# A change to a kernel

A Trainium2 kernel in raw Bass. Each change is traced through the code before it is run; then its result is given, and at the end why.

## The inputs

From the reference program:

~~~python
kernel_name = 'mk_gps_d2_gnn_r16_c71a63'
~~~

The reference program's inputs, by name, type and shape:

~~~text
x: float32 [625, 512]
src: int32 [20000]
dst: int32 [20000]
edge_weight: float32 [20000]
L0_gnn_weight: float32 [512, 512]
L0_mix_Wq: float32 [512, 512]
L0_mix_bq: float32 [512]
L0_mix_Wk: float32 [512, 512]
L0_mix_bk: float32 [512]
L0_mix_Wv: float32 [512, 512]
L0_mix_bv: float32 [512]
L0_mix_Wp: float32 [512, 512]
L0_mix_bp: float32 [512]
L0_ffn_ln1_g: float32 [512]
L0_ffn_ln1_b: float32 [512]
L0_ffn_Wq: float32 [512, 512]
L0_ffn_bq: float32 [512]
L0_ffn_Wk: float32 [512, 512]
L0_ffn_bk: float32 [512]
L0_ffn_Wv: float32 [512, 512]
L0_ffn_bv: float32 [512]
L0_ffn_Wo: float32 [512, 512]
L0_ffn_bo: float32 [512]
L0_ffn_gate_W: float32 [512, 8]
L0_ffn_gate_b: float32 [8]
L0_ffn_W1: float32 [8, 512, 2048]
L0_ffn_b1: float32 [8, 2048]
L0_ffn_W2: float32 [8, 2048, 512]
L0_ffn_b2: float32 [8, 512]
L1_gnn_Wq: float32 [2, 512, 512]
L1_gnn_bq: float32 [2, 512]
L1_gnn_Wk: float32 [2, 512, 512]
L1_gnn_Wv: float32 [2, 512, 512]
L1_gnn_Wo: float32 [2, 512, 512]
L1_gnn_bo: float32 [2, 512]
L1_gnn_W1: float32 [2, 128, 512]
L1_gnn_b1: float32 [2, 128]
L1_gnn_W2: float32 [2, 512, 128]
L1_gnn_b2: float32 [2, 512]
L1_gnn_g1: float32 [2, 512]
L1_gnn_beta1: float32 [2, 512]
L1_gnn_g2: float32 [2, 512]
L1_gnn_beta2: float32 [2, 512]
L1_gnn_ln_g: float32 [512]
L1_gnn_ln_b: float32 [512]
L1_mix_qkv_weight: float32 [1536, 512]
L1_mix_proj_weight: float32 [512, 512]
L1_mix_proj_bias: float32 [512]
L1_ffn_Wg: float32 [512, 8]
L1_ffn_W1: float32 [8, 512, 128]
L1_ffn_b1: float32 [8, 128]
L1_ffn_W2: float32 [8, 128, 512]
L1_ffn_b2: float32 [8, 512]
~~~

## The kernel

This version passes the check below. Parts that the changes do not touch are left out, as marked.

~~~python
from contextlib import ExitStack
import concourse.bass as bass
from concourse import mybir
F32 = mybir.dt.float32
BF16 = mybir.dt.bfloat16
FP16 = mybir.dt.float16
I32 = mybir.dt.int32
U32 = mybir.dt.uint32
F32R = mybir.dt.float32r
ALU = mybir.AluOpType
ACT = mybir.ActivationFunctionType
AX = mybir.AxisListType.X
N = 625
D = 512
P = 128
KC = D // P
NC = 5
NP = N // NC
EDGES = 20000
ET = EDGES // NP
GT = 6
KG = -(-ET // GT)
TP = ET + GT - 1
DW = 32
NW = -(-N // DW)
SW = N + 3
EX = 8
FF = 2048
FC = FF // P
TT = 64
MAXT = (N + EX * (TT - 1)) // TT
# ... lines 32 to 35 left out
ASCALE = HD ** -0.5
# ... lines 37 to 42 left out
COLS = {}
_n = 0
for _name, _w in [("mix_bq", 4), ("ln1_g", 4), ("ln1_b", 4), ("ffn_bq", 4), ("ffn_bk", 4)] + [
        (f"{v}{l}", w) for l in range(2) for v, w in
        [("bq", 4), ("bo", 4), ("b1", 1), ("b2", 4), ("g1", 4), ("beta1", 4), ("g2", 4), ("beta2", 4)]] + [
        ("moe_b1", EX * FC), ("l1_b1", EX)]:
    COLS[_name] = (_n, _w)
    _n += _w
NCOL = _n
ROWS = {n: i for i, n in enumerate(
    ["mix_bk", "mix_bv", "mix_bp", "ffn_bv", "ffn_bo", "ln1_g", "ln1_b", "ln_g", "ln_b", "proj_b"])}
RING = [("gnnW", "hp"), ("mixWq", "mq"), ("mixWk", "mk"), ("mixWv", "mv"), ("mixWp", "mM"), ("ffnWo", "ao"),
        ("gnnWo0", "wo0"), ("m1k", "nk"), ("m1q", "nq"), ("gnnWo1", "wo1"), ("m1v", "nv"), ("m1p", "nM")]
# ... lines 56 to 62 stand in the diff
    "pb": (3, "a"), "h1b": (13, "v"), "o1": (5, "v"),
}
def staggered(product, turned):
# ... lines 66 to 72 stand in the diff
SLOT = {}
OWNER = {}
COUNT = {s: k for s, (k, _) in STAGES.items()}
_slot = 0
for _o in ORDER:
    if isinstance(_o, int):
        _slot += (_o - _slot) % 8
        continue
    for _s, _i in ([(_o, _i) for _i in range(COUNT[_o])] if isinstance(_o, str) else _o):
        POS[_s, _i] = len(UNIT)
# ... lines 83 to 91 left out
def freed_count(engine, unit):
    return sum(e == engine for e in UNIT[:unit + 1])
def build(nc, ins, out):
    ctx = ExitStack()
    with ctx:
        def sem(name):
            return ctx.enter_context(nc.semaphore(name))
        def sb(name, shape, dt=F32):
            return ctx.enter_context(nc.sbuf_tensor(name, shape, dt))
        xres = sb("xres", [NP, NC, D])
        cnt_adj = sb("cnt_adj", [NP, NC, N])
        ident = sb("ident", [P, P])
# ... lines 104 to 115 left out
        small = sb("small", [P, 688])
        idx = sb("idx", [NP, NC], U32)
        tiles = sb("tiles", [1, 3, EX], I32)
# ... lines 119 to 121 left out
        def at(off, p, *dims):
            n = 1
            for d in dims:
                n *= d
            v = arena[0:p, off:off + n]
            if len(dims) == 2:
                return v.rearrange("p (a b) -> p a b", b=dims[1])
            if len(dims) == 3:
                return v.rearrange("p (a b c) -> p a b c", b=dims[1], c=dims[2])
            return v
        o_ring = 8192
        o_T = o_ring + 2 * KC * D
        o_N = o_T + 3 * KC * N
        o_A = o_N + 3 * NC * D
# ... lines 136 to 138 left out
        N1, N2, N3 = [at(o_N + i * NC * D, NP, NC, D) for i in range(3)]
# ... lines 140 to 148 left out
        oa = [0]
        def take(p, *dims, dt=F32):
            n = 1
            for d in dims:
                n *= d
            w = n if dt in (F32, I32) else (n + 1) // 2
            v = arena[0:p, oa[0]:oa[0] + w]
            oa[0] += w
            assert oa[0] <= AR
            if dt != F32:
                v = v.bitcast(dt)[:, 0:n]
            if len(dims) == 2:
                return v.rearrange("p (a b) -> p a b", b=dims[1])
            if len(dims) == 3:
                return v.rearrange("p (a b c) -> p a b c", b=dims[1], c=dims[2])
            return v
# ... lines 165 to 188 left out
        oa[0] = o_A
# ... lines 190 to 200 left out
        oa[0] = o_A + 640
        fm = take(P, 3, D)
        kv_blocks, k_blocks = take(P, KC, P), take(P, KC, P)
        Q2 = at(o_N + NC * D, P, KC, N)
        Mw = [T3[:, :, 0:D], at(o_A + 6160, P, KC, D)]
        Zs = at(o_N + 2 * NC * D, P, KC, N)
        nvr = at(o_M, NP, NC, D)
        hid = at(o_A, P, N)
        GN = at(o_A + 3600, NP, NC, D)
        EW1 = [at(0, P, KC, FF), at(o_ring + 8192, P, KC, FF)]
        EW2 = [at(o_ring, P, FC, D), at(o_ring + 16384, P, FC, D)]
        o_E = o_ring + 3 * 8192
        xs = at(o_E, TT, D)
        xsT = at(o_E + 1024, P, KC, TT)
        hT = at(o_E + 1280, P, FC, TT)
        hs = at(o_E + 2304, P, FF // 2)
# ... lines 217 to 223 stand in the diff
        pbl = take(NP, 2, NC, P)
        PB = take(P, 2, N)
        hb = take(P, 2, 4, 320)
        h1T = at(o_T + KC * N, P, EX, N)
        psum = ctx.enter_context(nc.psum_tensor("psum", [P, 8 * 512], F32))
        def bank(b, p, w, off=0):
            return psum[0:p, 512 * b + off:512 * b + off + w]
        xs_dram = nc.dram_tensor("token_rows", [(MAXT + 2) * TT, D], F32, kind="Internal").ap()
        ys_dram = nc.dram_tensor("expert_rows", [MAXT * TT, D], F32, kind="Internal").ap()
        unit_full, freed_a, freed_v = sem("unit_full"), sem("freed_a"), sem("freed_v")
        ld_edges, ld_const, ld_rows = sem("ld_edges"), sem("ld_const"), sem("ld_rows")
        ld_x = sem("ld_x")
        ld_ring = [sem(f"ld_ring{i}") for i in range(2)]
        ld_ff = sem("ld_ff")
        consts = sem("consts")
        dve = sem("dve")
        ln_var, ln_sd, ln_out = sem("ln_var"), sem("ln_sd"), sem("ln_out")
        bn_var, bn_sd, bn_out = sem("bn_var"), sem("bn_sd"), sem("bn_out")
        win_ready, win_turned = sem("win_ready"), sem("win_turned")
        range_in, range_turned = sem("range_in"), sem("range_turned")
        range_cols, range_cum = sem("range_cols"), sem("range_cum")
        range_rows, range_ready = sem("range_rows"), sem("range_ready")
        dst_one, dst_parts = sem("dst_one"), sem("dst_parts")
        hot_ready, hot_free = sem("hot_ready"), sem("hot_free")
        win_full, cnt_out = sem("win_full"), sem("cnt_out")
        parts_out, part_sum, wt_out = sem("parts_out"), sem("part_sum"), sem("wt_out")
# ... lines 250 to 255 stand in the diff
        nbq_ready = sem("nbq_ready")
        A = []
        for a in range(3):
            A.append({n: sem(f"att{a}_{n}") for n in (
                "wq", "wk", "wv", "proj", "qk", "vc", "tail", "score", "max", "exp", "sum", "prob", "pT", "pTc",
                "av", "ctx")})
        gates_ready, slots_ready, scattered, zero_rows = (
            sem("gates_ready"), sem("slots_ready"), sem("scattered"), sem("zero_rows"))
        gathered = [sem(f"gathered{c}") for c in range(NC)]
        M = {n: sem(f"moe_{n}") for n in (
            "first0", "first1", "second0", "second1", "xs", "xsT", "xsTv", "h", "hs", "hT", "ha", "y", "yv",
            "st", "done")}
        p_top, pb_l = sem("p_top"), sem("pb_l")
        gl_in, gl_out = sem("gl_in"), sem("gl_out")
        h_in, h_g, h_out = sem("h_in"), sem("h_g"), sem("h_out")
        l1w, b2w = sem("l1w"), sem("b2w")
        x_done, stored = sem("x_done"), sem("stored")
        def full(eng, stage, i):
            eng.wait_ge(unit_full, POS[stage, i % COUNT[stage]] + 1)
        def stage_out(eng, stage, upto=None):
            e = STAGES[stage][1]
            eng.wait_ge(freed_a if e == "a" else freed_v, freed_count(e, POS[stage, (upto or COUNT[stage]) - 1]))
        def unit_bank(stage, i):
            return SLOT[stage, i] % 8
# ... lines 280 to 283 left out
        col = lambda name, i=0: cols[:, COLS[name][0] + i:COLS[name][0] + i + 1]
        row = lambda name: rows[:, ROWS[name], :]
        def window_ranges(engine):
            _, values = nc.values_load_multi_w_load_instructions(bounds[0:1, 0:NW], engines=[engine], min_val=1,
                                                                 max_val=NW * KG * 16384 + 64 * ET + KG)
# ... lines 289 to 293 left out
        def _(sp):
# ... lines 295 to 297 left out
            for p in SPLIT:
                sp.dma_start(xres[p], ins["x"][p]).then_inc(ld_x, 16)
# ... lines 300 to 331 left out
            full(sp, "mkv", -1)
# ... lines 333 to 338 left out
            def second_weights(buf, expert):
                sp.dma_start(EW2[buf], ins["moeW2"][expert]).then_inc(M[f"second{buf}"], 16)
                for q in range(2):
                    sp.dma_start(eb2[buf][q * TT:(q + 1) * TT, :],
                                 ins["moe_b2"][expert, q * (D // 2):(q + 1) * (D // 2)].partition_broadcast(TT)
                                 ).then_inc(M[f"second{buf}"], 16)
            full(sp, "ao", -1)
            second_weights(0, 0)
            full(sp, "gate0", -1)
# ... lines 348 to 353 stand in the diff
                for buf in range(2):
                    end = sp.value_load(tiles[0:1, 1, bass.ds(i * 2 + (buf + 1), 1)], min_val=1, max_val=MAXT)
                    sp.wait_ge(M["h"], end * 2)
                    first_weights(buf, i * 2 + (buf + 2))
                    sp.wait_ge(M["yv"], end + 1)
                    second_weights(buf, i * 2 + (buf + 2))
            for c in range(NC):
                sp.wait_ge(gathered[c], 16)
            def ff_loads(l):
                sp.dma_start(ffW1[:], ins[f"ffW1_{l}"]).then_inc(ld_ff, 16)
                sp.dma_start(ffW2[:], ins[f"ffW2_{l}"]).then_inc(ld_ff, 16)
            def later_loads():
# ... lines 366 to 371 stand in the diff
            def later_loads_2():
                for n in range(8, 11):
                    ring_load(n)
                full(sp, "ffb0", -1)
                ff_loads(1)
            sp.wait_ge(A[1]["proj"], 6 * PAIRS)
            attention_loads(2, "att2", later_loads_2)
            ring_load(11)
            for c in range(NC):
                sp.wait_ge(x_done, c + 1)
                for p in SPLIT:
                    sp.dma_start(out[p, c, :], xres[p, c, :]).then_inc(stored, 16)
            sp.wait_ge(stored, 32 * NC)
        @block.gpsimd
        def _(pool):
            def head_blocks(hd, ready, n):
                blocks = lambda t: t[:].rearrange("p (b d) -> p b d", d=hd)
                pool.affine_select(out=blocks(diag), in_=blocks(onesf), compare_op=ALU.is_gt, fill=0.0, base=1,
                                   pattern=[[-hd, P // hd], [0, hd]], channel_multiplier=1).then_inc(ready, 1)
                pool.wait_ge(ready, n)
                pool.affine_select(out=blocks(diag), in_=blocks(diag), compare_op=ALU.is_gt, fill=0.0, base=hd,
                                   pattern=[[hd, P // hd], [0, hd]], channel_multiplier=-1).then_inc(ready, 1)
            pool.memset(ident[:], 0.0).then_inc(consts, 1)
            pool.memset(onesf[:], 1.0).then_inc(consts, 1)
            pool.wait_ge(consts, 2)
            pool.affine_select(out=ident[:], in_=ident[:], compare_op=ALU.not_equal, fill=1.0, base=0,
                               pattern=[[-1, P]], channel_multiplier=1).then_inc(consts, 1)
            pool.affine_select(out=upper[:], in_=onesf[0:NP, 0:NP], compare_op=ALU.is_gt, fill=0.0, base=0,
                               pattern=[[1, NP]], channel_multiplier=-1).then_inc(consts, 1)
            pool.iota(iota_w[:, :], [[1, NW]], base=0, channel_multiplier=0,
                      allow_small_or_imprecise_dtypes=True).then_inc(consts, 1)
            pool.iota(iota_t[:, 0, :], [[1, ET]], base=1, channel_multiplier=0,
                      allow_small_or_imprecise_dtypes=True).then_inc(consts, 1)
            pool.iota(iota_t[:, 1, :], [[-1, ET]], base=ET, channel_multiplier=0,
                      allow_small_or_imprecise_dtypes=True).then_inc(consts, 1)
            pool.iota(iota_dst[:, :], [[1, DW]], base=0, channel_multiplier=0,
                      allow_small_or_imprecise_dtypes=True).then_inc(consts, 1)
            pool.iota(iota_src[:, :], [[1, SW + 1]], base=0, channel_multiplier=0,
                      allow_small_or_imprecise_dtypes=True).then_inc(consts, 1)
# ... lines 411 to 426 left out
            pool.wait_ge(ln_out, NC)
            pool.wait_ge(ld_rows, 32)
            for c in range(NC):
                pool.tensor_tensor(xres[:, c, :], xres[:, c, :], row("mix_bp"), ALU.add).then_inc(x_bp, 1)
            pool.wait_ge(consts, 16)
            for t in range(MAXT + 2):
                pool.dma_start(xs_dram[t * TT:(t + 1) * TT, :], zero_rows_sb).then_inc(
                    zero_rows if t <= MAXT else M["st"], 16)
                if t < MAXT:
                    pool.dma_start(ys_dram[t * TT:(t + 1) * TT, :], zero_rows_sb).then_inc(zero_rows, 16)
            full(pool, "yT", -1)
            head_blocks(32, diag_small, 1)
            for c in range(NC):
# ... lines 440 to 448 stand in the diff
            pool.wait_ge(idx_ready, 1)
# ... lines 450 to 477 stand in the diff
                    if n:
                        pool.wait_ge(x_biased, c + 1)
                    pool.tensor_tensor(xres[:, c, :], xres[:, c, :], row(name), ALU.add).then_inc(x_biased, 1)
        @block.tensor
        def _(pe):
            def take_bank(stage, i):
                n = bank_owner(stage, i)
                if n is not None:
                    e = UNIT[n]
                    pe.wait_ge(freed_a if e == "a" else freed_v, freed_count(e, n))
                return unit_bank(stage, i)
            def turn_chunk(stage, src, c):
                b = take_bank(stage, c)
                for k in range(KC):
                    mm = pe.transpose(bank(b, P, NP, NP * k), src[:, c, k * P:(k + 1) * P], ident[0:NP, 0:NP])
                mm.then_inc(unit_full, 1)
# ... lines 494 to 499 left out
            def product_chunk(stage, srcT, w, c):
# ... lines 501 to 504 left out
                mm.then_inc(unit_full, 1)
# ... lines 506 to 509 left out
            def product_cols(stage, srcT, n, also=lambda b: None):
                ring_ready(n)
                for m in range(KC):
                    for h, (o, w) in enumerate(HALF):
# ... lines 514 to 518 left out
                        mm.then_inc(unit_full, 1)
# ... lines 520 to 531 left out
            rows_to_cols("xnT0", N1, lambda c: pe.wait_ge(ln_out, c + 1))
# ... lines 533 to 575 left out
            for c in range(NC):
# ... lines 577 to 581 left out
                mm.then_inc(unit_full, 2)
            def key_values(stage, kr, vr):
# ... lines 584 to 588 left out
                mm.then_inc(unit_full, 1)
            def key_sums(stage, kr):
# ... lines 591 to 595 left out
                mm.then_inc(unit_full, 1)
            def denominators(stage, qT):
                for m in range(KC):
                    for h, (o, w) in enumerate(HALF):
                        b = take_bank(stage, 2 * m + h)
                        pe.matmul(bank(b, P, w), k_blocks[:, m, :], qT[:, m, o:o + w],
                                  start=True, stop=True).then_inc(unit_full, 1)
            def folded_weights(stage, n):
                ring_ready(n)
                for m in range(KC):
                    b = take_bank(stage, m)
                    pe.matmul(bank(b, P, D), kv_blocks[:, m, :], ring[n % 2][:, m, :],
                              start=True, stop=True).then_inc(unit_full, 1)
# ... lines 609 to 626 left out
            def turned_when_normal(stage, src, n, c):
                pe.wait_ge(ln_out, n * NC + c + 1)
# ... lines 629 to 745 left out
            turned_when_normal("tT", N3, 2, 1)
            gate_bank = take_bank("gate0", 0)
            stage_out(pe, "tT", 1)
            gate_chunk(gate_bank, T3, gateW, 0)
            product_chunk("ao", T2, ring[5 % 2], 4)
            for c in range(2, NC):
                turned_when_normal("tT", N3, 2, c)
                stage_out(pe, "tT", c)
                gate_chunk(gate_bank, T3, gateW, c - 1)
            stage_out(pe, "tT")
            gate_chunk(gate_bank, T3, gateW, NC - 1).then_inc(unit_full, 1)
            pe.wait_ge(gates_ready, 1)
            b = take_bank("rank", 0)
            onehot = small[0:NP, 640:688]
            pe.matmul(bank(b, NP, EX * (NC + 1)), upper[:], onehot, start=True, stop=False, skip_group_check=True)
            for d in range(1, NC + 1):
# ... lines 762 to 776 stand in the diff
                    b0 = pe.value_load(tiles[0:1, 1, bass.ds(i * 2 + par, 1)], min_val=0, max_val=MAXT - 1)
                    with pe.Fori(0, k) as j:
                        g = b0 + j
                        pe.wait_ge(M[f"first{par}"], i * 16 + 16)
                        pe.wait_ge(M["xsTv"], g + 1)
                        for b in range(2):
                            for k4 in range(KC):
                                for q in range(2):
                                    o = q * (FF // 2) + b * D
                                    mm = pe.matmul(psum[q * TT:(q + 1) * TT, 512 * b:512 * b + D], xsT[:, k4, :],
                                                   EW1[par][:, k4, o:o + D], start=(k4 == 0), stop=(k4 == KC - 1))
                            mm.then_inc(M["h"], 1)
                        for b in range(2):
                            pe.wait_ge(M["hs"], g * 2 + b + 1)
                            for j4 in range(4):
                                mm = pe.transpose(bank(2 + b, P, P, P * j4), hs[:, b * D + j4 * P:b * D + (j4 + 1) * P],
                                                  ident[:, :])
                            mm.then_inc(M["hT"], 1)
                            if b == 0:
                                tile_columns(g + 1)
                        pe.wait_ge(M[f"second{par}"], i * 48 + 48)
                        pe.wait_ge(M["yv"], g + 1)
                        for n in range(FC):
                            b, j4, q_ = n // 8, n // 2 % 4, n % 2
                            f = q_ * (FC // 2) + b * 4 + j4
                            if q_ == 0:
                                pe.wait_ge(M["ha"], g * 8 + n // 2 + 1)
                            for q in range(2):
                                mm = pe.matmul(psum[q * TT:(q + 1) * TT, 4 * 512:4 * 512 + D // 2], hT[:, f, :],
# ... lines 806 to 811 stand in the diff
                def out_unit(n):
                    m, (o, w) = n % KC, PART[n // KC]
                    b = take_bank(f"wo{l}", n)
                    for k in range(KC):
                        mm = pe.matmul(bank(b, P, w), ring[(6 + 3 * l) % 2][:, k, m * P:(m + 1) * P], T3[:, k, o:o + w],
                                       start=(k == 0), stop=(k == KC - 1))
                    mm.then_inc(unit_full, 1)
                def early_out(n, ctx):
# ... lines 820 to 834 left out
                for h, (o, w) in enumerate(HALF):
# ... lines 836 to 838 left out
                    mm.then_inc(unit_full, 1)
                stage_out(pe, f"ffa{l}")
                for m in range(KC):
                    for h, (o, w) in enumerate(HALF):
                        b = take_bank(f"ffb{l}", 2 * m + h)
                        mm = pe.matmul(bank(b, P, w), ffW2[:, m * P:(m + 1) * P], hid[:, o:o + w], start=True, stop=True)
                        mm.then_inc(unit_full, 1)
# ... lines 846 to 859 left out
            for c in range(NC):
# ... lines 861 to 863 left out
                mm.then_inc(unit_full, 1)
# ... lines 865 to 875 left out
            mm.then_inc(unit_full, 1)
            pe.wait_ge(l1w, 32)
            def hidden(stage, first):
                for n in range(COUNT[stage]):
# ... lines 880 to 885 left out
                    mm.then_inc(unit_full, 1)
            hidden("h1a", 0)
            pe.wait_ge(pb_l, 2)
            for w in range(2):
# ... lines 890 to 892 left out
                mm.then_inc(unit_full, 1)
# ... lines 894 to 896 left out
            mm.then_inc(unit_full, 1)
            hidden("h1b", COUNT["h1a"])
            for c in range(NC):
# ... lines 900 to 904 left out
                pe.matmul(bank(b, NP, D), twos[:], b2rows[:], start=False, stop=True).then_inc(unit_full, 1)
        @block.scalar
        def _(act):
            def chunk_view(b):
                return bank(b, P, KC * NP).rearrange("p (k n) -> p k n", k=KC)
            def cols_out(stage, dst):
                for c in range(NC):
                    full(act, stage, c)
                    act.activation(dst[:, :, c * NP:(c + 1) * NP], chunk_view(unit_bank(stage, c)),
                                   ACT.Copy).then_inc(freed_a, 1)
            def rows_out(stage, dst, func=ACT.Copy):
                for c in range(NC):
                    full(act, stage, c)
                    act.activation(dst[:, c, :], bank(unit_bank(stage, c), NP, D), func).then_inc(freed_a, 1)
# ... lines 919 to 924 left out
            def chunk_cols_out(stage, dst, c):
                full(act, stage, c)
                act.activation(dst[:, :, c * NP:(c + 1) * NP], chunk_view(unit_bank(stage, c)),
                               ACT.Copy).then_inc(freed_a, 1)
# ... lines 929 to 931 left out
            for w in range(NW):
# ... lines 933 to 935 left out
                act.activation(cntT[:, :, DW * w:DW * w + n], sums[:, :, 3 * DW:3 * DW + n], ACT.Copy).then_inc(cnt_out, 1)
                if w >= 2:
                    act.wait_ge(wt_out, w - 1)
                act.activation(parts[w % 2], sums[:, :, 0:3 * DW], ACT.Copy).then_inc(parts_out, 1)
# ... lines 940 to 948 left out
            act.wait_ge(zero_rows, 16 * (2 * MAXT + 1))
            act.wait_ge(M["st"], 16)
            def folded_out(stage, dst):
                for m in range(KC):
                    full(act, stage, m)
                    act.activation(dst[:, m, :], bank(unit_bank(stage, m), P, D), ACT.Copy).then_inc(freed_a, 1)
# ... lines 955 to 961 left out
            def attention(a, bk, early=lambda c: None):
                s = A[a]
                def projected(i, n):
# ... lines 965 to 967 left out
                    if n in (0, 3):
                        act.activation(qt[i % 2][:, o:o + w], src, ACT.Identity, bias=nbq[:, i + a * KC:i + a * KC + 1],
                                       scale=-ASCALE).then_inc(s["qk"], 1)
                    elif bk:
                        act.activation(kt[i % 2][:, o:o + w], src, ACT.Identity, bias=col(bk, i)).then_inc(s["qk"], 1)
                    else:
                        act.activation(kt[i % 2][:, o:o + w], src, ACT.Copy).then_inc(s["qk"], 1)
# ... lines 975 to 980 left out
                def turned_out(u):
                    if u >= 2:
                        act.wait_ge(s["av"], u - 1)
                    for h in range(2):
                        act.wait_ge(s["pT"], 3 * u + h + 1)
                        act.activation(PT[:, u % 2 * NC:u % 2 * NC + 4, h * NP:(h + 1) * NP],
                                       bank(3 + h, NP, 4 * NP).rearrange("p (j n) -> p j n", j=4),
                                       ACT.Copy).then_inc(s["pTc"], 1)
                    act.wait_ge(s["pT"], 3 * u + 3)
                    act.activation(PT[:, u % 2 * NC + 4, :], bank(5, NP, 2 * NP), ACT.Copy).then_inc(s["pTc"], 1)
# ... lines 991 to 1016 left out
            def token_cols(c):
                full(act, "tT", c)
                for k in range(KC):
                    i_ = act.activation(T3[:, k, c * NP:(c + 1) * NP], bank(unit_bank("tT", c), P, NP, NP * k),
                                        ACT.Identity, bias=col("ln1_b", k), scale=col("ln1_g", k))
                i_.then_inc(freed_a, 1)
# ... lines 1023 to 1032 left out
            with act.Fori(0, EX) as e:
                k = act.value_load(tiles[0:1, 0, bass.ds(e, 1)], min_val=1, max_val=KT)
                b0 = act.value_load(tiles[0:1, 1, bass.ds(e, 1)], min_val=0, max_val=MAXT - 1)
                with act.Fori(0, k) as j:
                    g = b0 + j
                    act.wait_ge(M["y"], g + 1)
                    for b in range(2):
                        act.wait_ge(M["hT"], g * 2 + b + 1)
                        for j4 in range(4):
                            for q in range(2):
                                f = q * (FC // 2) + b * 4 + j4
                                done = act.activation(hT[:, f, :], bank(2 + b, P, TT, P * j4 + TT * q),
                                                      ACT.Gelu_apprx_tanh,
# ... lines 1046 to 1051 stand in the diff
                act.wait_ge(bn_var, n + 1)
                act.activation(small[:, 40:44], small[:, 30:34], ACT.Sqrt).then_inc(bn_sd, 1)
            for l in range(2):
                attention(1 + l, None)
                batch_deviation(2 * l)
                if l == 0:
                    rows_out("nk", N1, ACT.Relu)
                else:
                    rows_out("nv", nvr)
                for h, (o, w) in enumerate(HALF):
                    full(act, f"ffa{l}", h)
                    act.activation(hid[:, o:o + w], bank(unit_bank(f"ffa{l}", h), P, w), ACT.Relu,
                                   bias=col(f"b1{l}")).then_inc(freed_a, 1)
# ... lines 1065 to 1078 left out
            def scaled_rows(c):
                act.wait_ge(scale_5, c + 1)
                act.activation(N1[:, c, :], xres[:, c, :], ACT.Identity, bias=small[0:NP, 65 + c:66 + c],
                               scale=small[0:NP, 60 + c:61 + c]).then_inc(ln_out, 1)
# ... lines 1083 to 1094 left out
            for w in range(2):
                full(act, "pb", w)
                act.activation(PB[:, w, 0:4 * NP], bank(unit_bank("pb", w), P, 4 * NP), ACT.Copy).then_inc(freed_a, 1)
            full(act, "pb", 2)
            act.activation(PB[:, :, 4 * NP:N], bank(unit_bank("pb", 2), P, 2 * NP).rearrange("p (w n) -> p w n", w=2),
                           ACT.Copy).then_inc(freed_a, 1)
            for n in range(16):
# ... lines 1102 to 1104 left out
                for q in range(2):
                    if q == 0:
                        act.wait_ge(h_in, n + 1)
                    else:
                        act.wait_ge(freed_v, freed_count("v", POS[stage, u]))
                    act.activation(hb[:, n % 2, 2 + q, 0:w], hb[:, n % 2, q, 0:w], ACT.Gelu,
                                   bias=col("l1_b1", f)).then_inc(h_g, 1)
        @block.vector
        def _(ve):
            done = [0]
            def link(ins_):
                done[0] += 1
                ins_.then_inc(dve, 1)
                ve.wait_ge(dve, done[0])
            def chunk_stats(src, c):
                return ve.bn_stats(small[0:NP, 6 * c:6 * c + 6], src[:, c, :])
            def norm_moments():
                for c in range(NC):
                    i_ = ve.bn_aggr(small[0:NP, 50 + 2 * c:52 + 2 * c], small[0:NP, 6 * c:6 * c + 6])
# ... lines 1124 to 1134 left out
            def chunk_normal(n, src, dst, c):
# ... lines 1136 to 1138 left out
                ve.tensor_scalar(dst[:, c, :], src[:, c, :], small[0:NP, 50 + 2 * c:51 + 2 * c], rstd,
                                 ALU.subtract, ALU.mult).then_inc(ln_out, 1)
            def norm_apply(n, src, dst):
                mv = small[0:NP, 50:60].rearrange("p (c t) -> p c t", t=2)
                norm_scales(n)
                for c in range(NC):
                    i_ = ve.tensor_scalar(dst[:, c, :], src[:, c, :], mv[:, c, 0:1], small[0:NP, 60 + c:61 + c],
                                          ALU.subtract, ALU.mult)
                    i_.then_inc(ln_out, 1)
# ... lines 1148 to 1172 left out
            for s in range(2):
                i_ = ve.tensor_scalar(t_in[:, s, :], iota_w, t_lo[:, s:s + 1], None, ALU.is_ge)
            link(i_)
            for s in range(2):
                i_ = ve.scalar_tensor_tensor(t_in[:, s, :], iota_w, t_hi[:, s:s + 1], t_in[:, s, :], ALU.is_le, ALU.mult)
            i_.then_inc(range_in, 1)
            ve.wait_ge(ld_x, 32)
            for c in range(NC):
                i_ = chunk_stats(xres, c)
# ... lines 1182 to 1220 left out
            for n in range(8):
# ... lines 1222 to 1228 left out
                i_ = ve.tensor_tensor(T2[:, m, o:o + w], fm[:, 2, 0:w], fm[:, 1, 0:w], ALU.max)
# ... lines 1230 to 1274 left out
            for n in range(8):
# ... lines 1276 to 1280 left out
                ve.tensor_tensor(T2[:, m, o:o + w], T2[:, m, o:o + w], z, ALU.mult).then_inc(freed_v, 1)
            for c in range(NC):
                full(ve, "agg", c)
                ve.wait_ge(x_bp, c + 1)
                i_ = ve.scalar_tensor_tensor(xres[:, c, :], bank(unit_bank("agg", c), NP, D), 0.0, xres[:, c, :],
                                             ALU.max, ALU.add)
                i_.then_inc(freed_v, 1)
# ... lines 1288 to 1290 left out
            for a, name in enumerate(["ffn_bq", "bq0", "bq1"]):
                ve.tensor_scalar(nbq[:, a * KC:(a + 1) * KC], cols[:, COLS[name][0]:COLS[name][0] + KC], -ASCALE,
                                 None, ALU.mult).then_inc(nbq_ready, 1)
            def attention(a, bv, dst, early=lambda c: None):
# ... lines 1295 to 1313 left out
                def scaled(u):
# ... lines 1315 to 1321 left out
                    for h in range(2):
                        ve.tensor_scalar(Sx[u % 3][h], Sx[u % 3][h], inv[:, h:h + 1], None,
                                         ALU.mult).then_inc(s["prob"], 1)
                def context_out(u):
                    i, c = divmod(u, NC)
                    ve.wait_ge(s["av"], u + 1)
                    ve.tensor_copy(dst[:, i, c * NP:(c + 1) * NP],
                                   psum[:, 5 * 512 + 256:5 * 512 + 256 + NP]).then_inc(s["ctx"], 1)
# ... lines 1330 to 1357 left out
            gw = small[0:NP, 330:335]
            v5 = small[0:NP, 335:340]
            bc = lambda x: x.unsqueeze(2).to_broadcast([NP, NC, EX])
            def exp_gates(stage, n, bias):
                full(ve, stage, 0)
                v = bank(unit_bank(stage, 0), NP, NC * WMIN).rearrange("p (c e) -> p c e", e=WMIN)[:, :, 0:EX]
                if bias:
                    i_ = ve.tensor_tensor(lg, v, gate_b[:].unsqueeze(1).to_broadcast([NP, NC, EX]), ALU.add)
                else:
                    i_ = ve.tensor_copy(lg, v)
                i_.then_inc(freed_v, 1)
                ve.wait_ge(freed_v, freed_count("v", POS[stage, 0]))
                link(ve.tensor_reduce(mx, lg, AX, ALU.max))
                ve.tensor_tensor(lg, lg, bc(mx), ALU.subtract).then_inc(gl_in, 1)
# ... lines 1372 to 1376 left out
            for e in range(EX):
                i_ = ve.memset(e8[:, e:e + 1], float(EX - e))
            i_ = ve.memset(small[0:NP, 680:688], 0.0)
# ... lines 1380 to 1384 left out
            ve.tensor_tensor(one, e8.unsqueeze(1).to_broadcast([NP, NC, EX]), bc(v5), ALU.is_equal).then_inc(gates_ready, 1)
            steps = small[0:NP, 500:500 + KT]
            over = small[0:NP, 512:512 + EX * KT].rearrange("p (e k) -> p e k", k=KT)
            for k in range(KT):
                i_ = ve.memset(steps[:, k:k + 1], k * TT + 0.5 if k else -1.0)
# ... lines 1390 to 1395 left out
            big = small[0:NP, 378:386]
            link(ve.tensor_copy(cnt_e, bank(b, NP, EX, EX * NC)))
            link(ve.tensor_tensor(over, cnt_e.unsqueeze(2).to_broadcast([NP, EX, KT]),
                                  steps.unsqueeze(1).to_broadcast([NP, EX, KT]), ALU.is_gt))
# ... lines 1400 to 1403 left out
                ve.tensor_copy(sums_[p + 1][:, 0:w], sums_[p][:, 0:w])
                link(ve.tensor_tensor(sums_[p + 1][:, w:EX], sums_[p][:, w:EX], sums_[p][:, 0:EX - w], ALU.add))
            link(ve.tensor_tensor(ft, sums_[3], nt, ALU.subtract))
            link(ve.tensor_scalar(big, ft, float(TT), None, ALU.mult))
            ve.tensor_tensor(tmp, bank(b, NP, NC * EX).rearrange("p (c e) -> p c e", e=EX),
                             big.unsqueeze(1).to_broadcast([NP, NC, EX]), ALU.add).then_inc(freed_v, 1)
            ve.wait_ge(freed_v, freed_count("v", POS["rank", 0]))
# ... lines 1411 to 1426 stand in the diff
                    b0 = ve.value_load(tiles[0:1, 1, bass.ds(i * 2 + par, 1)], min_val=0, max_val=MAXT - 1)
                    with ve.Fori(0, k) as j:
                        g = b0 + j
                        for b in range(2):
                            ve.wait_ge(M["h"], g * 2 + b + 1)
                            ve.tensor_copy(hs[:, b * D:(b + 1) * D], bank(b, P, D)).then_inc(M["hs"], 1)
                        tile_columns(g + 1)
                        ve.wait_ge(M["y"], g + 2)
                        ve.wait_ge(M["st"], g * 32 + 16)
# ... lines 1436 to 1443 stand in the diff
            def batch_norm(n, g, beta):
                for m in range(KC):
                    for h, (o, w) in enumerate(HALF):
                        i_ = ve.bn_stats(small[:, 400 + 12 * m + 6 * h:406 + 12 * m + 6 * h], T2[:, m, o:o + w])
                link(i_)
                for m in range(KC):
                    i_ = ve.bn_aggr(small[:, 460 + 2 * m:462 + 2 * m], small[:, 400 + 12 * m:412 + 12 * m])
                link(i_)
# ... lines 1452 to 1455 left out
                link(ve.tensor_tensor(small[:, 474:478], small[:, 470:474], cols[:, COLS[g][0]:COLS[g][0] + 4], ALU.mult))
                link(ve.tensor_tensor(small[:, 478:482], small[:, 474:478], mv[:, :, 0], ALU.mult))
                link(ve.tensor_tensor(small[:, 482:486], cols[:, COLS[beta][0]:COLS[beta][0] + 4], small[:, 478:482],
                                      ALU.subtract))
                for m in range(KC):
                    i_ = ve.tensor_scalar(T2[:, m, :], T2[:, m, :], small[:, 474 + m:475 + m], small[:, 482 + m:483 + m],
                                          ALU.mult, ALU.add)
                    i_.then_inc(bn_out, 1)
                ve.wait_ge(bn_out, 4 * (n + 1))
            def add_cols(stage, base, bias, parts, also=lambda n: None):
                for n in range(8):
# ... lines 1467 to 1471 left out
                    ve.scalar_tensor_tensor(T2[:, m, o:o + w], bank(unit_bank(stage, n), P, w), col(bias, m),
                                            base[:, m, o:o + w], ALU.add, ALU.add).then_inc(freed_v, 1)
                    also(n)
                ve.wait_ge(freed_v, freed_count("v", POS[stage, 7]))
            def divide_queries(n):
# ... lines 1477 to 1479 left out
                i_ = ve.tensor_tensor(Q2[:, m, o:o + w], Q2[:, m, o:o + w], Zs[:, m, o:o + w], ALU.mult)
# ... lines 1481 to 1495 left out
            def add_product(c):
                full(ve, "np", c)
                ve.tensor_tensor(xres[:, c, :], bank(unit_bank("np", c), NP, D), xres[:, c, :], ALU.add).then_inc(freed_v, 1)
                ve.wait_ge(freed_v, freed_count("v", POS["np", c]))
            ve.wait_ge(x_biased, 2 * NC)
            add_product(0)
            for c in range(NC):
                full(ve, "gN", c)
                i_ = ve.bn_stats(small[0:NP, 6 * c:6 * c + 6], bank(unit_bank("gN", c), NP, D))
# ... lines 1505 to 1507 left out
            for c in range(NC):
                ve.scalar_tensor_tensor(GN[:, c, :], bank(unit_bank("gN", c), NP, D), small[0:NP, 50 + 2 * c:51 + 2 * c],
                                        row("ln_g"), ALU.subtract, ALU.mult).then_inc(freed_v, 1)
                ve.wait_ge(freed_v, freed_count("v", POS["gN", c]))
                i_ = ve.scalar_tensor_tensor(xres[:, c, :], GN[:, c, :], small[0:NP, 60 + c:61 + c], xres[:, c, :],
                                             ALU.mult, ALU.add)
            link(i_)
            ve.nop().then_inc(ln_out, NC)
            def row_scales(c):
# ... lines 1517 to 1519 left out
                ve.scalar_tensor_tensor(small[0:NP, 65 + c:66 + c], small[0:NP, 50 + 2 * c:51 + 2 * c], -1.0, rstd,
                                        ALU.mult, ALU.mult).then_inc(scale_5, 1)
# ... lines 1522 to 1529 left out
            for c in range(NC):
                i_ = ve.max(small[0:NP, 500 + 8 * c:508 + 8 * c], ex[:, c, :])
# ... lines 1532 to 1539 left out
            for w in range(2):
                ve.tensor_copy(pbl[:, w, :, :], pr[:, :, w].unsqueeze(2).to_broadcast([NP, NC, P])).then_inc(pb_l, 1)
# ... lines 1542 to 1547 left out
            for n in range(16):
# ... lines 1549 to 1554 left out
                for q in range(2):
                    ve.tensor_tensor(mine[:, q, 0:w], bank(b, P, w), PB[:, q, o:o + w], ALU.mult).then_inc(
# ... lines 1557 to 1560 left out
            for c in range(NC):
                full(ve, "o1", c)
                ve.tensor_tensor(xres[:, c, :], bank(unit_bank("o1", c), NP, D), xres[:, c, :], ALU.add).then_inc(x_done, 1)
# ... lines 1564 to 1614 left out
~~~

## The check

Each version is built for the chip and then run in the instruction-level simulator with its race detector on. The run must end, and the outputs must be finite and agree with the reference within bounds. A version can fail by a data race, a semaphore race, a deadlock, NaN or inf, wrong values, a read of memory that it has not written, or a refusal by the build. The simulator fills memory that was never written with NaN and refuses most reads of bytes that still belong to an earlier tile.

## Change 1, to the kernel above

~~~diff
--- before.py
+++ after.py
@@ -56,7 +56,7 @@
 STAGES = {
     "xnT0": (5, "a"), "hp": (5, "a"), "mq": (8, "v"), "mk": (5, "v"), "mv": (5, "v"), "cntR": (10, "v"),
     "mkv": (1, "v"), "mks": (1, "v"), "mM": (4, "a"), "mz": (8, "v"), "agg": (5, "v"), "mp": (5, "v"), "yT": (5, "a"),
-    "ao": (5, "v"), "tT": (5, "a"), "gate0": (1, "v"), "rank": (1, "v"), "xnT1": (5, "a"),
+    "ao": (5, "v"), "tT": (5, "a"), "gate0": (1, "v"), "rank": (1, "v"), "last": (5, "v"), "xnT1": (5, "a"),
     "wo0": (8, "v"), "nk": (5, "a"), "ffa0": (2, "a"), "ffb0": (8, "v"), "nq": (8, "a"),
     "nks": (1, "v"), "nz": (8, "a"), "wo1": (8, "v"), "nv": (5, "a"), "nkv": (1, "v"), "ffa1": (2, "a"),
     "ffb1": (8, "v"), "nM": (4, "a"), "np": (5, "v"), "gN": (5, "v"), "zT": (5, "a"), "gate1": (1, "v"), "h1a": (3, "v"),
@@ -66,7 +66,7 @@
     return [(product, 0), (product, 1), (product, 2), (turned, 0), (product, 3), (turned, 1), (product, 4),
             (turned, 2), (turned, 3), (turned, 4)]
 ORDER = ["xnT0", "hp", "mq", "mk", "mv", "cntR", "mkv", "mks", "mM", "mz", "agg", staggered("mp", "yT"),
-         6, staggered("ao", "tT"), "gate0", "rank", "xnT1", 6, "wo0", "nk", "ffa0", "ffb0", "nq", "nks", "nz",
+         6, staggered("ao", "tT"), "gate0", "rank", "last", "xnT1", 6, "wo0", "nk", "ffa0", "ffb0", "nq", "nks", "nz",
          6, "wo1", "nv", "nkv", "ffa1", "ffb1", "nM", [("np", 0)], "gN", [("np", c) for c in range(1, NC)], "zT", "gate1", "h1a", "pb", "h1b", "o1"]
 UNIT = []
 POS = {}
@@ -217,7 +217,13 @@
         ys = at(o_E + 3328, P, D // 2)
         eb2 = [at(o_E + 3584 + i * D // 2, P, D // 2) for i in range(2)]
         assert o_E + 3584 + D <= AR
-        yg = at(o_N, NP, NC, D)
+        yg = at(0, NP, NC, D)
+        tokens = at(o_A, NP, NC, D)
+        oa[0] = o_E + 3584 + D
+        last_hot = take(P, N)
+        slot_iota = take(NP, TT)
+        slot_hot = take(NP, NC, TT)
+        slot_rows = take(NP, NC, P)
         l1W1 = at(0, P, KC, EX * F1)
         l1W2 = at(4096, P, EX, D)
         oa[0] = o_A
@@ -250,6 +256,9 @@
         fm_min, fm_exp = sem("fm_min"), sem("fm_exp")
         token_rows, x_biased = sem("token_rows"), sem("x_biased")
         diag_small = sem("diag_small")
+        first_hot, iota_done, slot_wide, slot_turned, last_ready = (
+            sem("first_hot"), sem("iota_done"), sem("slot_wide"), sem("slot_turned"), sem("last_ready"))
+        x_gathered, y_scaled = sem("x_gathered"), sem("y_scaled")
         idx_ready, scale_5 = sem("idx_ready"), sem("scale_5")
         x_bp, y_bo = sem("x_bp"), sem("y_bo")
         mask_max, mask_ln, mask_out = sem("mask_max"), sem("mask_ln"), sem("mask_out")
@@ -348,6 +357,7 @@
             first_weights(1, 1)
             sp.wait_ge(scattered, 16 * NC)
             sp.wait_ge(M["xs"], 16)
+            sp.wait_ge(M["xsT"], 1)
             second_weights(1, 1)
             sp.wait_ge(slots_ready, 1)
             with sp.Fori(0, EX // 2 - 1) as i:
@@ -366,6 +376,7 @@
                 for n in range(6, 8):
                     ring_load(n)
                 ff_loads(0)
+                sp.wait_ge(ln_out, 4 * NC)
                 sp.dma_start(l1W1, ins["l1W1"]).then_inc(l1w, 16)
                 sp.dma_start(l1W2, ins["l1W2"]).then_inc(l1w, 16)
             attention_loads(1, "att1", later_loads)
@@ -440,9 +451,15 @@
                 pool.tensor_tensor(N1[:, c, :], N1[:, c, :], row("ffn_bo"), ALU.add).then_inc(y_bo, 1)
             for c in range(NC):
                 full(pool, "tT", c)
-                pool.tensor_tensor(N3[:, c, :], N3[:, c, :], row("ln1_g"), ALU.mult).then_inc(token_rows, 1)
+                pool.tensor_tensor(tokens[:, c, :], N3[:, c, :], row("ln1_g"), ALU.mult).then_inc(token_rows, 1)
                 pool.wait_ge(token_rows, 2 * c + 1)
-                pool.tensor_tensor(N3[:, c, :], N3[:, c, :], row("ln1_b"), ALU.add).then_inc(token_rows, 1)
+                pool.tensor_tensor(tokens[:, c, :], tokens[:, c, :], row("ln1_b"), ALU.add).then_inc(token_rows, 1)
+            pool.iota(slot_iota, [[1, TT]], base=0, channel_multiplier=0,
+                      allow_small_or_imprecise_dtypes=True).then_inc(iota_done, 1)
+            for q in range(2):
+                pool.wait_ge(iota_done, q + 1)
+                pool.iota(small[q * TT:(q + 1) * TT, 613:614], [[0, 1]], base=0, channel_multiplier=1,
+                          allow_small_or_imprecise_dtypes=True).then_inc(iota_done, 1)
             pool.wait_ge(token_rows, 2 * NC)
             pool.wait_ge(zero_rows, 16 * (2 * MAXT + 1))
             pool.wait_ge(M["st"], 16)
@@ -450,28 +467,29 @@
             for c in range(NC):
                 pool.indirect_dma_start(
                     out=xs_dram, out_offset=bass.IndirectOffsetOnAxis(ap=idx[:, c:c + 1], axis=0),
-                    in_=N3[:, c, :], in_offset=None).then_inc(scattered, 16)
+                    in_=tokens[:, c, :], in_offset=None).then_inc(scattered, 16)
             pool.wait_ge(scattered, 16 * NC)
-            pool.dma_start(xs, xs_dram[0:TT, :]).then_inc(M["xs"], 16)
-            pool.wait_ge(M["xsT"], 1)
             pool.dma_start(xs, xs_dram[TT:2 * TT, :]).then_inc(M["xs"], 16)
             pool.wait_ge(slots_ready, 1)
-            total_tiles = pool.value_load(tiles[0:1, 2, 0:1], min_val=EX, max_val=MAXT)
-            with pool.Fori(0, total_tiles) as g:
+            stored_tiles = pool.value_load(tiles[0:1, 2, 1:2], min_val=EX - 1, max_val=MAXT - 1)
+            with pool.Fori(0, stored_tiles) as g:
                 pool.wait_ge(M["xsT"], g + 2)
                 pool.dma_start(xs, xs_dram[bass.ds((g + 2) * TT, TT), :]).then_inc(M["xs"], 16)
                 pool.wait_ge(M["yv"], g + 2)
                 for q in range(2):
                     pool.dma_start(ys_dram[bass.ds(g * TT, TT), q * (D // 2):(q + 1) * (D // 2)],
                                    ys[q * TT:(q + 1) * TT, :]).then_inc(M["st"], 16)
-            pool.wait_ge(M["st"], total_tiles * 32 + 16)
-            pool.wait_ge(M["xs"], total_tiles * 16 + 32)
-            pool.wait_ge(M["yv"], total_tiles + 1)
+            pool.wait_ge(M["st"], stored_tiles * 32 + 16)
+            pool.wait_ge(M["xs"], stored_tiles * 16 + 16)
+            pool.wait_ge(M["h"], stored_tiles * 2)
             pool.nop().then_inc(M["done"], 1)
             for c in range(NC):
                 pool.indirect_dma_start(
                     out=yg[:, c, :], out_offset=None, in_=ys_dram,
                     in_offset=bass.IndirectOffsetOnAxis(ap=idx[:, c:c + 1], axis=0)).then_inc(gathered[c], 16)
+            for c in range(NC):
+                pool.wait_ge(y_scaled, c + 1)
+                pool.tensor_tensor(xres[:, c, :], yg[:, c, :], xres[:, c, :], ALU.add).then_inc(x_gathered, 1)
             pool.wait_ge(ln_out, 4 * NC)
             for n, name in enumerate(["ln_b", "proj_b"]):
                 for c in range(NC):
@@ -762,15 +780,25 @@
                 mm = pe.matmul(bank(b, NP, EX * (NC + 1 - d), EX * d), onesf[0:NP, 0:NP],
                                onehot[:, 0:EX * (NC + 1 - d)], start=False, stop=(d == NC), skip_group_check=True)
             mm.then_inc(unit_full, 1)
+            pe.wait_ge(first_hot, 1)
+            for k4 in range(KC):
+                for c in range(NC):
+                    mm = pe.matmul(bank(5, P, TT, TT * k4), N3[:, c, k4 * P:(k4 + 1) * P], slot_hot[:, c, :],
+                                   start=(c == 0), stop=(c == NC - 1))
+            mm.then_inc(M["xsT"], 1)
+            pe.wait_ge(slot_wide, 1)
+            for c in range(NC):
+                mm = pe.matmul(psum[:, 6 * 512 + (c // 4) * 512 + (c % 4) * NP:6 * 512 + (c // 4) * 512 + (c % 4 + 1) * NP],
+                               slot_rows[:, c, :], ident[0:NP, 0:NP], start=True, stop=True)
+            mm.then_inc(slot_turned, 1)
             pe.wait_ge(slots_ready, 1)
             pe.nop().then_inc(M["y"], 1)
             def tile_columns(n):
-                pe.wait_ge(M["xs"], n * 16 + 16)
+                pe.wait_ge(M["xs"], n * 16)
                 pe.matmul(bank(5, P, TT), xs[:, 0:P], ident[0:TT, 0:TT], start=True, stop=True)
                 for k4 in range(1, KC):
                     mm = pe.transpose(bank(5, P, TT, TT * k4), xs[:, k4 * P:(k4 + 1) * P], ident[0:TT, 0:TT])
                 mm.then_inc(M["xsT"], 1)
-            tile_columns(0)
             with pe.Fori(0, EX // 2) as i:
                 for par in range(2):
                     k = pe.value_load(tiles[0:1, 0, bass.ds(i * 2 + par, 1)], min_val=1, max_val=KT)
@@ -806,6 +834,15 @@
                                                EW2[par][:, f, q * (D // 2):(q + 1) * (D // 2)],
                                                start=(n == 0), stop=(n == FC - 1))
                         mm.then_inc(M["y"], 1)
+            total_tiles = pe.value_load(tiles[0:1, 2, 0:1], min_val=EX, max_val=MAXT)
+            pe.wait_ge(M["yv"], total_tiles + 1)
+            pe.wait_ge(last_ready, 2)
+            for c in range(NC):
+                b = take_bank("last", c)
+                for q in range(2):
+                    mm = pe.matmul(bank(b, NP, D // 2, q * (D // 2)), last_hot[q * TT:(q + 1) * TT, c * NP:(c + 1) * NP],
+                                   ys[q * TT:(q + 1) * TT, :], start=True, stop=True)
+                mm.then_inc(unit_full, 1)
             rows_to_cols("xnT1", N2, lambda c: pe.wait_ge(ln_out, 3 * NC + c + 1))
             stage_out(pe, "xnT1")
             for l in range(2):
@@ -1046,6 +1083,9 @@
                                                       bias=cols[:, bass.ds(e * FC + (COLS["moe_b1"][0] + f), 1)])
                             done.then_inc(M["ha"], 1)
             act.activation(small[0:1, 94:95], onesf[0:1, 0:1], ACT.Sqrt)
+            for c in range(NC):
+                act.wait_ge(gathered[c], 16)
+                act.activation(yg[:, c, :], yg[:, c, :], ACT.Copy, scale=small[0:NP, 330 + c:331 + c]).then_inc(y_scaled, 1)
             deviation(3)
             cols_out("xnT1", T1)
             def batch_deviation(n):
@@ -1411,16 +1451,31 @@
             link(ve.tensor_tensor(tmp, tmp, one, ALU.mult))
             link(ve.tensor_reduce(v5, tmp, AX, ALU.add))
             ve.tensor_copy(idx[:], v5).then_inc(idx_ready, 1)
+            ve.wait_ge(iota_done, 3)
+            ve.tensor_tensor(slot_hot, slot_iota.unsqueeze(1).to_broadcast([NP, NC, TT]),
+                             v5.unsqueeze(2).to_broadcast([NP, NC, TT]), ALU.is_equal).then_inc(first_hot, 1)
             link(ve.tensor_tensor(big[:, 0:1], ft[:, EX - 1:EX], nt[:, EX - 1:EX], ALU.add))
+            ve.tensor_scalar(tiles[:, 2, 1:2], big[0:1, 0:1], -1.0, None, ALU.add)
             link(ve.tensor_copy(tiles[:, 2, 0:1], big[0:1, 0:1]))
             link(ve.tensor_copy(tiles[:, 0, :], nt[0:1, :]))
             ve.tensor_copy(tiles[:, 1, :], ft[0:1, :]).then_inc(slots_ready, 1)
             ve.wait_ge(slots_ready, 1)
             ve.nop().then_inc(M["yv"], 1)
+            link(ve.tensor_scalar(big[:, 1:2], big[:, 0:1], float(TT), float(-TT), ALU.mult, ALU.add))
+            ve.tensor_scalar(slot_rows, v5.unsqueeze(2).to_broadcast([NP, NC, P]), big[:, 1:2], None,
+                             ALU.subtract).then_inc(slot_wide, 1)
+            ve.wait_ge(M["xsT"], 1)
+            for k4 in range(KC):
+                i_ = ve.tensor_scalar(xsT[:, k4, :], bank(5, P, TT, TT * k4), col("ln1_g", k4), col("ln1_b", k4),
+                                      ALU.mult, ALU.add)
+            i_.then_inc(M["xsTv"], 1)
+            ve.wait_ge(slot_turned, 1)
+            for o, w in ((0, 4 * NP), (4 * NP, NP)):
+                ve.tensor_scalar(last_hot[:, o:o + w], psum[:, 6 * 512 + o // (4 * NP) * 512:6 * 512 + o // (4 * NP) * 512 + w],
+                                 small[:, 613:614], None, ALU.is_equal).then_inc(last_ready, 1)
             def tile_columns(n):
                 ve.wait_ge(M["xsT"], n + 1)
                 ve.tensor_copy(xsT.rearrange("p a b -> p (a b)"), bank(5, P, KC * TT)).then_inc(M["xsTv"], 1)
-            tile_columns(0)
             with ve.Fori(0, EX // 2) as i:
                 for par in range(2):
                     k = ve.value_load(tiles[0:1, 0, bass.ds(i * 2 + par, 1)], min_val=1, max_val=KT)
@@ -1436,8 +1491,11 @@
                         ve.wait_ge(M[f"second{par}"], i * 48 + 48)
                         ve.tensor_tensor(ys, bank(4, P, D // 2), eb2[par], ALU.add).then_inc(M["yv"], 1)
             for c in range(NC):
-                ve.wait_ge(gathered[c], 16)
-                link(ve.scalar_tensor_tensor(xres[:, c, :], yg[:, c, :], gw[:, c:c + 1], xres[:, c, :], ALU.mult, ALU.add))
+                full(ve, "last", c)
+                ve.wait_ge(x_gathered, c + 1)
+                ve.scalar_tensor_tensor(xres[:, c, :], bank(unit_bank("last", c), NP, D), gw[:, c:c + 1], xres[:, c, :],
+                                        ALU.mult, ALU.add).then_inc(freed_v, 1)
+                ve.wait_ge(freed_v, freed_count("v", POS["last", c]))
                 i_ = chunk_stats(xres, c)
             link(i_)
             layer_norm(3, xres, N2)
~~~

### Trace

1. The diff, hunk by hunk.
 - `STAGES`/`ORDER`: new stage "last", 5 units, freed by VectorE, between "rank" and "xnT1".
 - Arena: `yg` moves to offset 0; `tokens` at `o_A`; `last_hot`, `slot_iota`, `slot_hot`, `slot_rows` after `o_E + 3584 + D`.
 - Seven semaphores are added.
 - SP: waits `M["xsT"]` 1 before `second_weights(1, 1)`, and `ln_out` 4*NC before the l1 weights.
 - Pool: tokens go to `tokens`, not in place in N3; iotas to `slot_iota` and `small[:, 613]`; tile 0 is not loaded; one store fewer; other waits before the gather; a Pool add of `yg` into `xres`.
 - PE: tile 0 by one-hot product into bank 5; slot numbers turned into banks 6 and 7; `tile_columns` waits `n * 16`; "last" product.
 - ScalarE scales `yg`; VectorE builds the one-hots and adds "last".

2. Stage bookkeeping. From slot 6: ao0=6, ao1=7, ao2=0, tT0=1, ao3=2, tT1=3, ao4=4, tT2=5, tT3=6, tT4=7, gate0=0, rank=1. So "last" takes banks 2..6 and xnT1 takes 7,0,1,2,3; `6` then realigns wo0. PE raises `unit_full` in the order rank, last, xnT1, and VectorE raises `freed_v` for rank and then last, as ORDER counts them.

3. Is bank 5 free for the tile 0 product? Its last managed unit is tT2, and `stage_out(pe, "tT")` precedes the final gate chunk. That wait also frees tT3 and tT4, hence banks 6 and 7. Four accumulation groups run one after another in bank 5, each closed before the next `start`; clearing written-bits afterwards loses no data.

4. Tile 0 data. `N3[:, c, ...]` is [125,128] and `slot_hot[:, c, :]` is [125,64], giving [128,64] per k4. VectorE applies `ln1_g`, `ln1_b` by column, matching the stored rows `N3*g + b`. Empty slots receive b instead of 0; no token reads them. N3 is no longer changed in place, so the unscaled rows survive.

5. Can `second_weights(1, 1)` overwrite N3 or `tokens`? EW2[1] spans words 24576..32768, N3 24908..27468, `tokens` 27468..30028. SP waits `scattered` 80 and now `M["xsT"]` 1, which is raised by the product's final matmul. Both are covered.

6. `M["xs"]` counts, T tiles (8..17). Pool loads tile 1 (16), then in trip g loads tile g+2 after `xsT` g+2. There are T-1 trips, so T loads and 16T in total. PE waits 16 for n=1 at g=0 and 16T for n=T at g=T-1. The last load reads tile T, at most 17, and `xs_dram` has MAXT+2 = 19. `xsT` is 1 from the product plus one per `tile_columns`, so trip g=T-2 waits T, which trip T-2 on PE supplies.

7. Deadlock around the handshakes? VectorE raises `first_hot`, `slots_ready` and `slot_wide` before waiting `xsT` 1; PE needs `first_hot`, then `slot_wide`, then `slots_ready`; VectorE then waits `slot_turned`. Pool raises `iota_done` 1, 2, 3 before it waits for idx. Every wait is fed by an earlier instruction of another queue.

8. Stores: T-1 trips add 32 each over the initial 16. VectorE at g=T-1 waits `(T-1)*32+16`, exactly the final value. The last tile's `ys` stays in SBUF. `ys_dram` rows of that tile remain the zeros of the earlier fill (`zero_rows` waited), so gathered rows of last-tile tokens are 0 and the two contributions do not double up.

9. The last product. `big[:, 0:1]` = T and `big[:, 1:2]` = 64T-64; `slot_rows` = slot minus that, turned so each partition holds it per token. `small[:, 613]` is 0..63 in each half, so `last_hot` selects row p mod 64. `ys` keeps columns q*256.. in half q, and the output offset is `q * (D // 2)`. Bank 6 holds 500 columns and bank 7 holds 125. Shapes and values agree.

10. Are banks 2..6 idle by then? PE waits `M["yv"]` T+1, after VectorE's reads of banks 4 and 5; ScalarE's reads of 2 and 3 precede `ha`, already waited; bank 6 is read for `last_hot`, and `last_ready` 2 is waited.

11. The two K=64 products at partitions 0 and 64 write one bank at disjoint columns. The Trainium skill's PSUM page warns that different row tiles may not access one bank at the same time. This is a genuine chip hazard; PE starts and completes its matmuls in program order, and no printed line shows whether the simulator overlaps row tiles. It stays a risk, not a certain failure.

12. `yg` at 0..2560 overlaps EW1[0], 0..8192. Pool waits `M["h"]` 2(T-1) before gathering. Each expert has at least one tile, so the last tile belongs to expert 7 (par 1); expert 6's first products are all done. Overwrite by l1W1 at 0 is closed by `sp.wait_ge(ln_out, 4 * NC)`, since norm 3 follows `x_gathered`.

13. Which waits went? `M["yv"]` T+1 before the gather is gone. `gathered` formerly told SP that the whole expert phase was over. Now it covers tiles up to T-2 (the store count includes their `yv`), while the last tile may still read EW1[1] (16384..24576), EW2[1] and `eb2`. Ring buffers at 8192..12288 lie in EW2[0], finished with. The l1 weights persist in 0..8192 through attention 2, so attention weights are not there. Where attention 1's weights land is in omitted lines; if they were within 16384..36864, SP would race with the last tile. The printed lines do not settle it.

14. `tokens` chunk 0 is written once tT0 is full, possibly before the last attention chunk ends. What lies at `o_A` then is omitted. The iotas come after tT4, hence after ao4, when attention 0 is over.

15. The `xres` chain: ScalarE scales `yg` after `gathered`, Pool adds after `y_scaled`, VectorE adds "last" after `x_gathered` and waits its own `freed_v` before statistics. Pool's later biases wait `ln_out` 4*NC. The gate scale operand is a [125,1] fp32 column, legal for ScalarE.

16. Space: the new views end at word 36864+1649 = 38513, checked against AR, whose value is omitted.

17. Weighing. Counts, banks and values all close. The remaining risks are SP's weight loads after the weakened `gathered`, the row-tile pair in one bank, and `tokens` at `o_A`. The riskiest new access is the gather into `yg` over EW1[0], closed by `pool.wait_ge(M["h"], stored_tiles * 2)`. A pass is the likelier forecast, with a data race as the alternative.

Verdict before the run: it passes the check (chance of passing: 64 in 100).

### Result

The version failed with a data race.

~~~text
PsumBankConflict: PSUM bank conflict (core 0): PE WRITE(psum) and the earlier PE WRITE(psum) both use PSUM bank 2, partitions 0-31, and nothing orders them: the earlier instruction is PE instruction #3006 and engine PE is only synchronized with PE instructions through #3005. PSUM collision: two Tensor Engine matmuls from different row tiles (stationary operands at SBUF partitions 0 and 64, tiling mode 64x128) write the same PSUM bank quadrant (partitions 0-124 and 0-124) without ordering. The PE array runs different row tiles of one tiling mode concurrently; on trn2 this is NRT error 1004 (PSUM_COLLISION) at 4 or more fp32 columns per matmul and silently wrong sums at 1-2 columns.
Prior Instruction I-5087 :  PE Matmult wait:S[freed_v]>=52 out=[dt.float32@psum_set+1024:[[4096, 125], [1, 256]]] in=[dt.float32@arena_set+36096:[[39085, 64], [1, 256]], dt.float32@arena_set+36864:[[39085, 64], [1, 125]]] start_tensor_calc=True stop_tensor_calc=True tile_size=(64, 128) tile_position=(0, 0) 
Current Instruction I-5088 :  PE Matmult out=[dt.float32@psum_set+1280:[[4096, 125], [1, 256]]] in=[dt.float32@arena_set+2537536:[[39085, 64], [1, 256]], dt.float32@arena_set+2538304:[[39085, 64], [1, 125]]] start_tensor_calc=True stop_tensor_calc=True tile_size=(64, 128) tile_position=(64, 0)  update:S[unit_full]++1
~~~

## Trying a fix

Step 11 found this pair: instructions I-5087 and I-5088 are `q` = 0 and 1 of the "last" product at `c` = 0, with row tiles at partitions 0 and 64, both writing bank 2. Program order does not separate row tiles. A completion wait between the two is needed for every `c`.

~~~diff
--- before.py
+++ after.py
@@ -260,4 +260,5 @@
             sem("first_hot"), sem("iota_done"), sem("slot_wide"), sem("slot_turned"), sem("last_ready"))
         x_gathered, y_scaled = sem("x_gathered"), sem("y_scaled")
+        last_half = sem("last_half")
         idx_ready, scale_5 = sem("idx_ready"), sem("scale_5")
         x_bp, y_bo = sem("x_bp"), sem("y_bo")
@@ -843,4 +844,7 @@
                     mm = pe.matmul(bank(b, NP, D // 2, q * (D // 2)), last_hot[q * TT:(q + 1) * TT, c * NP:(c + 1) * NP],
                                    ys[q * TT:(q + 1) * TT, :], start=True, stop=True)
+                    if q == 0:
+                        mm.then_inc(last_half, 1)
+                        pe.wait_ge(last_half, c + 1)
                 mm.then_inc(unit_full, 1)
             rows_to_cols("xnT1", N2, lambda c: pe.wait_ge(ln_out, 3 * NC + c + 1))
~~~

The `q` = 0 matmul raises `last_half` on completion, and PE waits for `c + 1` before `q` = 1, so the row tiles never overlap in banks 2 to 6. The semaphore reaches 5, and `unit_full` still rises once per chunk. One more semaphore is used. The larger risk is a fault that the early stop hid: SP's weight loads behind the weakened `gathered`, whose addresses rest partly on left-out lines. A pass is likelier. Chance of passing: 77 in 100.

The patched version passed the check.

The run confirms that the completion wait on `last_half` between the two halves clears the reported pair, and that the weight loads of step 13 and the writes to `tokens` of step 14 raise nothing in this check; the patched version was not run on a chip. The `q` = 1 matmul of one chunk and the `q` = 0 matmul of the next still have no completion wait between them, but they write different banks, so the row tiles may overlap there without a collision. The patch cures the fault. It gives up the overlap of the two row tiles of each chunk, and keeps one bank and one `unit_full` increment per chunk.

## Why change 1 failed

The deciding rule is on the Trainium skill's PSUM page: different row tiles may not access one bank at the same time, and software must order them; disjoint columns do not help. Before the change no such pair stood here, since the last tile went through `ys_dram` and the gather. The fault is real on the chip too: the page reports error 1004 at four or more fp32 columns per matmul, and here there are 256.

The trace in hindsight. Step 11 found the exact pair, then let it go: "It stays a risk, not a certain failure." It leaned on PE completing matmuls in program order, although the same skill page makes row tiles the exception and leaves their synchronization to software. The printed slices at partitions 0 and 64, one `b`, and no wait between them sufficed, on every schedule. Step 17 then said that "Counts, banks and values all close", which was false for the banks of "last". It listed the pair only among the remaining risks, called the gather into `yg` the riskiest new access and forecast a pass. A smaller slip, without effect on the verdict, is in step 7: not every wait is fed by another queue, since Pool's own instructions raise the `iota_done` that Pool waits for, and VectorE waits for the `slots_ready` that it raised itself.

The code also offered a contrast: the existing paired matmuls of the expert's first product put q on the output partitions, `psum[q * TT:(q + 1) * TT, ...]`, making column tiles, which may share a bank. The new loop put q on the contraction partitions.

Steps 13 and 14 left suspicions on SP's weight loads and on `tokens`; the patched version changes neither place and passed the check, so the race detector found nothing there. The lines that would show why are left out, so the printed code alone does not settle either place.

To carry over. When a change slices matmul operands at different start partitions with fewer than 128 contraction rows, check that no two different row tiles of one tiling mode write the same 32-partition quadrant of one PSUM bank without a completion wait or an explicit drain between them. Different banks are the simple choice; PE program order and disjoint columns do not suffice.
